# A change to a kernel

A Trainium2 kernel in raw Bass. Each change is traced through the code before it is run; then its result is given, and at the end why.

## The inputs

From the reference program:

~~~python
kernel_name = 'mk_rec_standalone_d1_rec_r8_511c1a'
~~~

The reference program's inputs, by name, type and shape:

~~~text
r_x_dense: float32 [512, 13]
r_x_sparse: int32 [512, 26]
L0_rec_emb_tables: float32 [26, 6250, 64]
L0_rec_w1: float32 [2002, 2002]
L0_rec_b1: float32 [2002]
L0_rec_w2: float32 [2002, 1]
L0_rec_b2: float32 [1]
~~~

## The kernel

This version passes the check below.

~~~python
from contextlib import ExitStack
import concourse.bass as bass
from concourse import mybir
ALU = mybir.AluOpType
ACT = mybir.ActivationFunctionType
AX = mybir.AxisListType
F32 = mybir.dt.float32
F32R = mybir.dt.float32r
I32 = mybir.dt.int32
U32 = mybir.dt.uint32
P = 128
BATCH, DENSE, FIELDS, VOCAB, K = 512, 13, 26, 6250, 64
PAIRS = FIELDS * (FIELDS - 1) // 2
HID = DENSE + FIELDS * K + PAIRS
BT = BATCH // P
ZT = FIELDS // 2
ROWS_G = FIELDS * FIELDS
HALF = FIELDS // 2
BLOCK_A = [9, 9, 7]
INNER = [n * HALF for n in BLOCK_A]
IT = len(BLOCK_A)
NT = ZT + IT
INNER_AT = [0, 0, DENSE]
ONES_AT = DENSE + INNER[-1]
KROWS = [P] * ZT + INNER[:-1] + [ONES_AT + 1]
CHUNKS = [[(0, 502), (502, 500)], [(1002, 500), (1502, 500)]]
HALF_AT = [0, 1002]
HALF_W = [1002, 1000]
HW = max(HALF_W)
RAW = 5
HL = 5
GROUPS = P // 4
PER_BANK = 4
ROUNDS = GROUPS // PER_BANK
AUX = 6
LEAD = 3
WARM = 20
PACED = 8
FETCH = 14
PIECES = ([(0, t, h) for t in range(ZT) for h in (0, 1)]
          + [(0, t, h) for h in (1, 0) for t in range(ZT, NT)]
          + [(1, t, 1) for t in range(NT)] + [(2, t, 0) for t in range(NT)])
PIECE = {key: n for n, key in enumerate(PIECES)}
CELLS = {(0, 0): {0: 0, 1: 4}, (0, 1): {0: 2},
         (1, 1): {1: 0, 2: 2, 3: 4},
         (2, 0): {2: 0, 3: 2}}
RINGED = [n for n, (ph, t, h) in enumerate(PIECES) if t < ZT]
def products(ph, t):
    return [("product", PIECE[ph, t, h], bt) for h in ((0, 1) if ph == 0 else (2 - ph,)) for bt in CELLS[ph, h]]
def inner_products(ph, h, bt):
    return [("product", PIECE[ph, t, h], bt) for t in range(ZT, NT)]
def mixed(a, b):
    out = []
    for n in range(max(len(a), len(b))):
        out += a[n:n + 1] + b[n:n + 1]
    return out
def make_steps():
    def gram(bt):
        return [("gram", bt, rnd) for rnd in range(ROUNDS)]
    todo = [("transpose", 0, 0)]
    for t in range(ZT - 1):
        p = products(0, t)
        todo += p[:1] + [("transpose", 0, t + 1)] + p[1:]
    p = products(0, ZT - 1)
    g = gram(0) + [("bounce", 0)] + gram(1) + [("bounce", 1)]
    w = [("split", n, (q,)) for n in IN_HALVES for q in (0, 1)]
    todo += [("constants",)] + g[:4] + p[:1] + g[4:7] + w[:1] + g[7:10] + w[1:2] + g[10:11] + w[2:3] + p[1:2]
    todo += g[11:13] + w[3:] + g[13:15] + [("inner", 0)] + g[15:] + p[2:]
    todo += inner_products(0, 1, 0)
    todo += mixed(inner_products(0, 0, 0), [("inner", 1), ("transpose", 1, 0)])
    todo += mixed(inner_products(0, 0, 1), [("transpose", 1, t) for t in (1, 2, 3)])
    for t in range(ZT - 4):
        p = products(1, t)
        todo += p[:-1] + [("transpose", 1, t + 4)] + p[-1:]
    p = [s for t in range(ZT - 4, ZT) for s in products(1, t)]
    for bt in (2, 3):
        g = gram(bt)
        for n in range(0, ROUNDS, 2):
            todo += [p.pop(0)] + g[n:n + 2]
        todo += [("bounce", bt)]
    todo += p[:4] + [("inner", 2)] + p[4:]
    todo += inner_products(1, 1, 1) + inner_products(1, 1, 2)[:1] + [("inner", 3)]
    todo += inner_products(1, 1, 2)[1:] + inner_products(1, 1, 3)
    todo += [s for t in range(ZT) for s in products(2, t)] + inner_products(2, 0, 2) + inner_products(2, 0, 3)
    steps, begun, split, loaded = [], 1 - LEAD, 0, 0
    left = [len(CELLS[ph, h]) for ph, t, h in PIECES]
    done = []
    for step in todo:
        if step[0] == "product":
            begun = max(begun, step[1])
        while True:
            if split in IN_HALVES and ("split", split, (1,)) in done:
                split += 1
            elif (split < min(begun + LEAD, len(PIECES) - 1) + 1 and (split < HL or left[split - HL] == 0)
                    and (split not in IN_HALVES or ("split", split, (1,)) in done)
                    and (split not in RINGED or RINGED.index(split) < loaded)):
                steps += [("split", split, (0, 1))]
                split += 1
            elif (loaded < len(RINGED) and RINGED[loaded] <= begun + FETCH
                  and (loaded < RAW or RINGED[loaded - RAW] < split)):
                steps.append(("load", loaded))
                loaded += 1
            else:
                break
        steps.append(step)
        if step[0] == "product":
            left[step[1]] -= 1
        done.append(step)
    return steps
IN_HALVES = [PIECE[0, t, 1] for t in (ZT, ZT + 1)]
STEPS = make_steps()
PRODUCTS = [s[1:] for s in STEPS if s[0] == "product"]
TRANSPOSES = [s[1:] for s in STEPS if s[0] == "transpose"]
W_SPLITS = [s for s in STEPS if s[0] == "split"]
SPLITS = [s for s in STEPS if s[0] in ("transpose", "inner")]
GRAMS = [s[1:] for s in STEPS if s[0] == "gram"]
AUX_USES = [[s for s in STEPS if s[0] in ("transpose", "gram") and s[2] % 2 == b] for b in range(2)]
COMPLETE = {}
for _k, (_n, _bt) in enumerate(PRODUCTS):
    if PIECES[_n][1] == NT - 1:
        COMPLETE[_k] = (PIECES[_n][0], CELLS[PIECES[_n][0], PIECES[_n][2]][_bt])
DRAINS = list(COMPLETE.values())
def split_count(bt, t):
    return SPLITS.index(("transpose", bt // 2, t) if t < ZT else ("inner", bt)) + 1
def w_split_count(n):
    return max(k for k, s in enumerate(W_SPLITS) if s[1] == n) + 1
def split_columns(n, qs):
    h = PIECES[n][2]
    return slice(CHUNKS[h][qs[0]][0] - HALF_AT[h], sum(CHUNKS[h][qs[-1]]) - HALF_AT[h])
def transposed_count(pair, t):
    return TRANSPOSES.index((pair, t)) + 1
def gram_count(bt, rnd):
    return GRAMS.index((bt, rnd)) + 1
def products_through(n):
    return max(k for k, p in enumerate(PRODUCTS) if p[0] == n) + 1
def build(nc, x_dense, x_sparse, emb, w1, b1, w2, b2, w_rows, out, gram_dram):
    with ExitStack() as ctx:
        def sb(name, shape, dt):
            return ctx.enter_context(nc.sbuf_tensor(name, shape, dt))
        def sem(name):
            return ctx.enter_context(nc.semaphore(name))
        x_idx = sb("x_idx", [P, BT, FIELDS], I32)
        field_base = sb("field_base", [P, BT, FIELDS], I32)
        wrap = sb("wrap", [P, BT, FIELDS], F32)
        wrapped = sb("wrapped", [P, BT, FIELDS], F32)
        row_idx = sb("row_idx", [P, BT, FIELDS], U32)
        w_row_idx = sb("w_row_idx", [P, IT], U32)
        dense = sb("dense", [P, BT, DENSE], F32)
        ones = sb("ones", [P, P], F32)
        ident = sb("ident", [P, P], F32)
        E = sb("E", [P, ZT, 2, 2, K], F32)
        ET = sb("ET", [P, GROUPS, 4, 32], F32)
        G = sb("G", [P, FIELDS, P], F32)
        x_in = sb("x_in", [P, BT, IT, P], F32)
        x_hi = sb("x_hi", [P, NT, BATCH], F32R)
        x_lo = sb("x_lo", [P, NT, BATCH], F32R)
        w_raw = sb("w_raw", [P, RAW, HW], F32)
        w_in = sb("w_in", [P, IT, HID], F32)
        w_hi = sb("w_hi", [P, HL, HW], F32R)
        w_lo = sb("w_lo", [P, HL, HW], F32R)
        w2_all = sb("w2_all", [P, HID], F32)
        b2_all = sb("b2_all", [P, 1], F32)
        parts = sb("parts", [P, BT, 4], F32)
        logit = sb("logit", [P, BT], F32)
        result = sb("result", [P, BT], F32)
        bank = [ctx.enter_context(nc.psum_tensor(f"bank{n}", [P, 512], F32)) for n in range(8)]
        idx_landed = sem("idx_landed")
        base_ready = sem("base_ready")
        idx_step = sem("idx_step")
        idx_ready = sem("idx_ready")
        w_row_idx_landed = sem("w_row_idx_landed")
        bias_landed = sem("bias_landed")
        consts_landed = sem("consts_landed")
        dense_landed = sem("dense_landed")
        ones_ready = sem("ones_ready")
        ident_ready = sem("ident_ready")
        et_pad_ready = sem("et_pad_ready")
        ones_row_ready = sem("ones_row_ready")
        w_in_landed = sem("w_in_landed")
        e_landed = [[sem(f"e_landed{t}_{r}") for r in range(2)] for t in range(ZT)]
        w_landed = [sem(f"w_landed{n}") for n in range(RAW)]
        dense_transposed = sem("dense_transposed")
        dense_copied = sem("dense_copied")
        e_transposed = sem("e_transposed")
        et0_ready = sem("et0_ready")
        et1_ready = sem("et1_ready")
        x_hi_ready = sem("x_hi_ready")
        x_split = sem("x_split")
        w_hi_ready = sem("w_hi_ready")
        w_split = sem("w_split")
        products_done = sem("products_done")
        cell_done = sem("cell_done")
        drained = sem("drained")
        gram_done = sem("gram_done")
        g_copied_act = sem("g_copied_act")
        g_copied_dve = sem("g_copied_dve")
        g_stored = sem("g_stored")
        x_in_landed = [sem(f"x_in_landed{bt}") for bt in range(BT)]
        logit_ready = sem("logit_ready")
        result_ready = sem("result_ready")
        out_stored = sem("out_stored")
        emb_rows = emb.rearrange("f v k -> (f v) k")
        z_rows = w1[DENSE:DENSE + FIELDS * K, :].rearrange("(t p) n -> t p n", p=P)
        def w_source(n):
            ph, t, h = PIECES[n]
            if t < ZT:
                return w_raw[0:P, RINGED.index(n) % RAW, 0:HALF_W[h]]
            return w_in[0:KROWS[t], t - ZT, HALF_AT[h]:HALF_AT[h] + HALF_W[h]]
        def w_parts(n):
            ph, t, h = PIECES[n]
            return (w_hi[0:KROWS[t], n % HL, 0:HALF_W[h]], w_lo[0:KROWS[t], n % HL, 0:HALF_W[h]])
        def x_parts(pair, t):
            b = slice(2 * pair * P, (2 * pair + 2) * P)
            return x_hi[:, t, b], x_lo[:, t, b]
        INNER_PARTS = [(KROWS[ZT], slice(0, IT - 1)), (KROWS[NT - 1], slice(IT - 1, IT))]
        def x_inner_parts(bt, rows, tiles):
            b = slice(bt * P, (bt + 1) * P)
            return [x[0:rows, ZT + tiles.start:ZT + tiles.stop, b] for x in (x_hi, x_lo)]
        def et_view(src, r, f):
            return src[64 * f:64 * f + 64, r * P:(r + 1) * P].rearrange("k (s g) -> k s g", s=4)
        def et_place(r, t, f):
            return ET[64 * r:64 * r + 64, :, :, 2 * t + f].rearrange("k g s -> k s g")
        def gram_view(src, s):
            v = src[32 * s:32 * s + FIELDS, 0:PER_BANK * 4 * FIELDS]
            return v.rearrange("i (g s j) -> i g s j", g=PER_BANK, s=4)[:, :, s, :]
        def gram_place(r, s, rnd):
            v = G[32 * r:32 * r + FIELDS, :, 32 * s + PER_BANK * rnd:32 * s + PER_BANK * (rnd + 1)]
            return v.rearrange("i j g -> i g j")
        block = ctx.enter_context(nc.Block())
        @block.sync
        def _(sp):
            sp.dma_start(x_idx[:], x_sparse.rearrange("(p t) f -> p t f", t=BT)).then_inc(idx_landed, 16)
            for step in STEPS:
                if step[0] == "load":
                    m = step[1]
                    ph, t, h = PIECES[RINGED[m]]
                    if 3 <= m < PACED:
                        sp.wait_ge(e_landed[(m - 3) // 2][(m - 3) % 2], 32)
                    if m >= RAW:
                        sp.wait_ge(w_split, w_split_count(RINGED[m - RAW]))
                    sp.dma_start(w_source(RINGED[m]), z_rows[t, :, HALF_AT[h]:HALF_AT[h] + HALF_W[h]])\
                      .then_inc(w_landed[m % RAW], 16)
                    if m == 2 * RAW:
                        sp.dma_start(w_in[ONES_AT:ONES_AT + 1, IT - 1, :], b1.rearrange("(a n) -> a n", a=1))\
                          .then_inc(bias_landed, 16)
                if step[0] == "constants":
                    sp.dma_start(w2_all[:], w2.rearrange("n o -> (o n)").partition_broadcast(P))\
                      .then_inc(consts_landed, 16)
                    sp.dma_start(b2_all[:], b2.partition_broadcast(P)).then_inc(consts_landed, 16)
                if step[0] == "bounce":
                    bt = step[1]
                    r = bt % 2
                    sp.wait_ge(g_copied_act, gram_count(bt, ROUNDS - 1))
                    sp.wait_ge(g_copied_dve, gram_count(bt, ROUNDS - 1))
                    sp.dma_start(gram_dram[bt].rearrange("(i j) b -> i j b", i=FIELDS), G[32 * r:32 * r + FIELDS])\
                      .then_inc(g_stored, 16)
                    sp.wait_ge(g_stored, 16 * (bt + 1))
                    if bt == 0:
                        sp.wait_ge(ones_row_ready, 1)
                    a0 = 0
                    for m, n in enumerate(BLOCK_A):
                        flat = gram_dram[bt, (FIELDS + 1) * a0:(FIELDS + 1) * (a0 + n), :]
                        sp.dma_start(x_in[INNER_AT[m]:INNER_AT[m] + INNER[m], bt, m, :],
                                     flat.rearrange("(a d) b -> a d b", a=n)[:, 1:1 + HALF, :])\
                          .then_inc(x_in_landed[bt], 16)
                        a0 += n
            sp.wait_ge(result_ready, 1)
            sp.dma_start(out.rearrange("(p t) o -> p (t o)", t=BT), result[:]).then_inc(out_stored, 16)
            sp.wait_ge(out_stored, 16)
        @block.gpsimd
        def _(pool):
            nc.gpsimd.iota(field_base[:], [[0, BT], [VOCAB, FIELDS]], base=0, channel_multiplier=0)\
              .then_inc(base_ready, 1)
            nc.gpsimd.memset(ones[:], 1.0).then_inc(ones_ready, 1)
            nc.gpsimd.memset(ET[:, :, :, FIELDS:32], 0.0).then_inc(et_pad_ready, 1)
            pool.wait_ge(ones_ready, 1)
            nc.gpsimd.affine_select(out=ident[:], in_=ones[:], compare_op=ALU.is_equal, fill=0.0, base=0,
                                    pattern=[[-1, P]], channel_multiplier=1).then_inc(ident_ready, 1)
            pool.wait_ge(idx_ready, 1)
            for pair in range(2):
                for t in range(ZT):
                    if pair == 1:
                        pool.wait_ge(e_transposed, transposed_count(0, t))
                    for r in range(2):
                        for f in range(2):
                            at = row_idx[:, 2 * pair + r, 2 * t + f:2 * t + f + 1]
                            nc.gpsimd.indirect_dma_start(
                                out=E[:, t, r, f, :], out_offset=None, in_=emb_rows,
                                in_offset=bass.IndirectOffsetOnAxis(ap=at, axis=0)).then_inc(e_landed[t][r], 16)
                if pair == 0:
                    pool.wait_ge(w_row_idx_landed, 16)
                    for m in range(IT):
                        n = INNER_AT[m] + INNER[m]
                        nc.gpsimd.indirect_dma_start(
                            out=w_in[0:n, m, :], out_offset=None, in_=w1,
                            in_offset=bass.IndirectOffsetOnAxis(ap=w_row_idx[0:n, m:m + 1], axis=0))\
                          .then_inc(w_in_landed, 16)
        @block.scalar
        def _(act):
            act.dma_start(dense[:], x_dense.rearrange("(p t) d -> p t d", t=BT))\
               .then_inc(dense_landed, 16)
            act.dma_start(w_row_idx[:], w_rows).then_inc(w_row_idx_landed, 16)
            act.wait_ge(dense_transposed, 1)
            nc.scalar.copy(x_in[0:DENSE, :, IT - 1, :],
                           bank[AUX][0:DENSE, :].rearrange("p (a b) -> p a b", a=BT)).then_inc(dense_copied, 1)
            for step in STEPS:
                if step[0] == "split":
                    n, qs = step[1:]
                    if PIECES[n][1] < ZT:
                        m = RINGED.index(n)
                        act.wait_ge(w_landed[m % RAW], 16 * (m // RAW + 1))
                    else:
                        act.wait_ge(w_in_landed, 16 * IT)
                        act.wait_ge(bias_landed, 16)
                    if n >= HL:
                        act.wait_ge(products_done, products_through(n - HL))
                    cols = split_columns(n, qs)
                    nc.scalar.copy(w_parts(n)[0][:, cols], w_source(n)[:, cols]).then_inc(w_hi_ready, 1)
                if step[0] == "transpose":
                    pair, t = step[1:]
                    src = bank[AUX + t % 2]
                    act.wait_ge(e_transposed, transposed_count(pair, t))
                    nc.scalar.copy(x_parts(pair, t)[0], src[:, 0:2 * P]).then_inc(x_hi_ready, 1)
                    if pair == 1:
                        act.wait_ge(gram_done, gram_count(1, ROUNDS - 1))
                    for r in ((0,), (0, 1))[pair]:
                        for f in range(2):
                            last = nc.scalar.copy(et_place(r, t, f), et_view(src, r, f))
                    last.then_inc(et0_ready, 1)
                if step[0] == "gram":
                    bt, rnd = step[1:]
                    act.wait_ge(gram_done, gram_count(bt, rnd))
                    if bt >= 2:
                        act.wait_ge(g_stored, 16 * (bt - 1))
                    for s in (0, 1):
                        last = nc.scalar.copy(gram_place(bt % 2, s, rnd), gram_view(bank[AUX + rnd % 2], s))
                    last.then_inc(g_copied_act, 1)
                if step[0] == "inner":
                    bt = step[1]
                    act.wait_ge(x_in_landed[bt], 16 * IT)
                    if bt == 0:
                        act.wait_ge(dense_copied, 1)
                        act.wait_ge(ones_row_ready, 1)
                    for rows, tiles in INNER_PARTS:
                        last = nc.scalar.copy(x_inner_parts(bt, rows, tiles)[0], x_in[0:rows, bt, tiles, :])
                    last.then_inc(x_hi_ready, 1)
            act.wait_ge(logit_ready, 1)
            act.wait_ge(consts_landed, 32)
            nc.scalar.activation(result[:], logit[:], ACT.Sigmoid, bias=b2_all[:, 0:1]).then_inc(result_ready, 1)
        @block.vector
        def _(dve):
            dve.wait_ge(idx_landed, 16)
            nc.vector.tensor_scalar(wrap[:], x_idx[:], 0.0, float(VOCAB), ALU.is_lt, ALU.mult).then_inc(idx_step, 1)
            dve.wait_ge(idx_step, 1)
            nc.vector.scalar_tensor_tensor(out=wrapped[:], in0=x_idx[:], scalar=float(VOCAB - 1), in1=wrap[:],
                                           op0=ALU.min, op1=ALU.add).then_inc(idx_step, 1)
            dve.wait_ge(idx_step, 2)
            dve.wait_ge(base_ready, 1)
            nc.vector.scalar_tensor_tensor(out=row_idx[:], in0=wrapped[:], scalar=0.0, in1=field_base[:],
                                           op0=ALU.max, op1=ALU.add).then_inc(idx_ready, 1)
            nc.vector.memset(x_in[96:ONES_AT + 1, :, IT - 1, :], 1.0).then_inc(ones_row_ready, 1)
            for step in STEPS:
                if step[0] == "split":
                    n, qs = step[1:]
                    dve.wait_ge(w_hi_ready, W_SPLITS.index(step) + 1)
                    cols = split_columns(n, qs)
                    hi, lo = [w[:, cols] for w in w_parts(n)]
                    nc.vector.tensor_tensor(lo, w_source(n)[:, cols], hi.bitcast(F32), ALU.subtract).then_inc(w_split, 1)
                if step[0] == "transpose":
                    pair, t = step[1:]
                    dve.wait_ge(x_hi_ready, SPLITS.index(step) + 1)
                    dve.wait_ge(et0_ready, transposed_count(pair, t))
                    hi, lo = x_parts(pair, t)
                    nc.vector.tensor_tensor(lo, bank[AUX + t % 2][:, 0:2 * P], hi.bitcast(F32), ALU.subtract)\
                      .then_inc(x_split, 1)
                    if pair == 0:
                        for f in range(2):
                            last = nc.vector.tensor_copy(et_place(1, t, f), et_view(bank[AUX + t % 2], 1, f))
                        last.then_inc(et1_ready, 1)
                if step[0] == "gram":
                    bt, rnd = step[1:]
                    dve.wait_ge(gram_done, gram_count(bt, rnd))
                    if bt >= 2:
                        dve.wait_ge(g_stored, 16 * (bt - 1))
                    for s in (2, 3):
                        last = nc.vector.tensor_copy(gram_place(bt % 2, s, rnd), gram_view(bank[AUX + rnd % 2], s))
                    last.then_inc(g_copied_dve, 1)
                if step[0] == "inner":
                    bt = step[1]
                    dve.wait_ge(x_hi_ready, SPLITS.index(step) + 1)
                    for rows, tiles in INNER_PARTS:
                        hi, lo = x_inner_parts(bt, rows, tiles)
                        last = nc.vector.tensor_tensor(lo, x_in[0:rows, bt, tiles, :], hi.bitcast(F32), ALU.subtract)
                    last.then_inc(x_split, 1)
                if step[0] == "product" and PIECES[step[1]][1] == NT - 1:
                    n, bt = step[1:]
                    ph, t, h = PIECES[n]
                    if (ph, CELLS[ph, h][bt]) == DRAINS[0]:
                        dve.wait_ge(consts_landed, 32)
                    for q, (at, width) in enumerate(CHUNKS[h]):
                        if q == 0:
                            dve.wait_ge(cell_done, DRAINS.index((ph, CELLS[ph, h][bt])) + 1)
                        else:
                            dve.wait_ge(products_done, PRODUCTS.index((n, bt)) + 1)
                        cell = bank[CELLS[ph, h][bt] + q][:, 0:width]
                        nc.vector.scalar_tensor_tensor(
                            out=cell, in0=cell, scalar=0.0, in1=w2_all[:, at:at + width], op0=ALU.max,
                            op1=ALU.mult, accum_out=parts[:, bt, 2 * h + q:2 * h + q + 1]).then_inc(drained, 1)
            dve.wait_ge(drained, 2 * len(DRAINS))
            nc.vector.tensor_reduce(logit[:], parts[:], AX.X, ALU.add).then_inc(logit_ready, 1)
        @block.tensor
        def _(pe):
            pe.wait_ge(ident_ready, 1)
            pe.wait_ge(dense_landed, 16)
            for bt in range(BT):
                last = nc.tensor.transpose(bank[AUX][0:DENSE, bt * P:(bt + 1) * P], dense[:, bt, :], ident[:])
            last.then_inc(dense_transposed, 1)
            for n in range(WARM):
                nc.tensor.matmul(bank[0][:, 0:P], ident[:], ones[:], start=True, stop=True)
            def wait_aux(step):
                uses = AUX_USES[step[2] % 2]
                n = uses.index(step)
                if n == 0:
                    if step[2] % 2 == 0:
                        pe.wait_ge(dense_copied, 1)
                elif uses[n - 1][0] == "transpose":
                    pair, t = uses[n - 1][1:]
                    if pair == 0:
                        pe.wait_ge(et1_ready, transposed_count(pair, t))
                    else:
                        pe.wait_ge(x_split, split_count(2 * pair, t))
                else:
                    pe.wait_ge(g_copied_act, gram_count(*uses[n - 1][1:]))
                    pe.wait_ge(g_copied_dve, gram_count(*uses[n - 1][1:]))
            for step in STEPS:
                if step[0] == "transpose":
                    pair, t = step[1:]
                    wait_aux(step)
                    for r in range(2):
                        pe.wait_ge(e_landed[t][r], 32 * (pair + 1))
                        last = nc.tensor.transpose(bank[AUX + t % 2][:, r * P:(r + 1) * P],
                                                   E[:, t, r, :, :].rearrange("p f k -> p (f k)"), ident[:])
                    last.then_inc(e_transposed, 1)
                if step[0] == "gram":
                    bt, rnd = step[1:]
                    r = bt % 2
                    wait_aux(step)
                    if rnd == 0:
                        if bt == 1:
                            pe.wait_ge(et1_ready, ZT)
                        else:
                            pe.wait_ge(et0_ready, ZT * (bt // 2 + 1))
                        if bt == 0:
                            pe.wait_ge(et_pad_ready, 1)
                    for q in range(PER_BANK):
                        e = ET[64 * r:64 * r + 64, PER_BANK * rnd + q]
                        last = nc.tensor.matmul(
                            bank[AUX + rnd % 2][:, q * 4 * FIELDS:(q + 1) * 4 * FIELDS],
                            e.rearrange("k s f -> k (s f)"), e[:, :, 0:FIELDS], start=True, stop=True)
                    last.then_inc(gram_done, 1)
                if step[0] == "product":
                    n, bt = step[1:]
                    ph, t, h = PIECES[n]
                    b0 = CELLS[ph, h][bt]
                    pe.wait_ge(w_split, w_split_count(n))
                    pe.wait_ge(x_split, split_count(bt, t))
                    if t == 0 and ph > 0:
                        pe.wait_ge(drained, 2 * (DRAINS.index((ph - 1, b0)) + 1))
                    hi, lo = w_parts(n)
                    xh = x_hi[0:KROWS[t], t, bt * P:(bt + 1) * P]
                    xl = x_lo[0:KROWS[t], t, bt * P:(bt + 1) * P]
                    for q, (at, width) in enumerate(CHUNKS[h]):
                        for m, (x, w) in enumerate(((xh, hi), (xh, lo), (xl, hi))):
                            cols = slice(at - HALF_AT[h], at - HALF_AT[h] + width)
                            last = nc.tensor.matmul(bank[b0 + q][:, 0:width], x, w[:, cols],
                                                    start=(t == 0 and m == 0), stop=(t == NT - 1 and m == 2))
                        if q == 0 and t == NT - 1:
                            last.then_inc(cell_done, 1)
                    last.then_inc(products_done, 1)
def kernel(r_x_dense, r_x_sparse, L0_rec_emb_tables, L0_rec_w1, L0_rec_b1, L0_rec_w2, L0_rec_b2):
    import numpy as np
    import concourse.bacc as bacc
    from concourse.bass_utils import run_bass_kernel_spmd
    triu = {}
    for i in range(FIELDS):
        for j in range(i + 1, FIELDS):
            triu[i, j] = DENSE + FIELDS * K + len(triu)
    w_rows = np.zeros((P, IT), np.uint32)
    w_rows[0:DENSE, IT - 1] = np.arange(DENSE)
    a0 = 0
    for m, n in enumerate(BLOCK_A):
        for a in range(n):
            for d in range(HALF):
                i, j = divmod((FIELDS + 1) * (a0 + a) + d + 1, FIELDS)
                w_rows[INNER_AT[m] + a * HALF + d, m] = triu[min(i, j), max(i, j)]
        a0 += n
    arrays = {
        "x_dense": np.ascontiguousarray(r_x_dense), "x_sparse": np.ascontiguousarray(r_x_sparse),
        "emb": np.ascontiguousarray(L0_rec_emb_tables), "w1": np.ascontiguousarray(L0_rec_w1),
        "b1": np.ascontiguousarray(L0_rec_b1), "w2": np.ascontiguousarray(L0_rec_w2),
        "b2": np.ascontiguousarray(L0_rec_b2), "w_rows": w_rows,
    }
    nc = bacc.Bacc("TRN2", target_bir_lowering=False, num_devices=1)
    args = [nc.dram_tensor(name, a.shape, mybir.dt.from_np(a.dtype), kind="ExternalInput").ap()
            for name, a in arrays.items()]
    out = nc.dram_tensor("out", (BATCH, 1), F32, kind="ExternalOutput").ap()
    gram_dram = nc.dram_tensor("gram_dram", (BT, ROWS_G, P), F32, kind="Internal").ap()
    build(nc, *args, out, gram_dram)
    return run_bass_kernel_spmd(nc, [arrays], core_ids=[0]).results[0]["out"]
~~~

## The check

Each version is built for the chip and then run in the instruction-level simulator with its race detector on. The run must end, and the outputs must be finite and agree with the reference within bounds. A version can fail by a data race, a semaphore race, a deadlock, NaN or inf, wrong values, a read of memory that it has not written, or a refusal by the build. The simulator fills memory that was never written with NaN and refuses most reads of bytes that still belong to an earlier tile.

## Change 1, to the kernel above

~~~diff
--- before.py
+++ after.py
@@ -57,21 +57,24 @@
 def make_steps():
     def gram(bt):
         return [("gram", bt, rnd) for rnd in range(ROUNDS)]
-    todo = [("transpose", 0, 0)]
-    for t in range(ZT - 1):
-        p = products(0, t)
-        todo += p[:1] + [("transpose", 0, t + 1)] + p[1:]
-    p = products(0, ZT - 1)
+    def first(t, h, bt):
+        return ("product", PIECE[0, t, h], bt)
+    todo = [("transpose", 0, 0), first(0, 0, 0), first(0, 1, 0), ("transpose", 0, 1), ("transpose", 1, 0)]
+    for t in range(1, ZT - 1):
+        todo += [first(t, 0, 0), ("transpose", 0, t + 1), first(t - 1, 0, 1), ("transpose", 1, t), first(t, 1, 0)]
+    t = ZT - 1
+    p = [first(t, 0, 0), first(t - 1, 0, 1), first(t, 1, 0), first(t, 0, 1)]
     g = gram(0) + [("bounce", 0)] + gram(1) + [("bounce", 1)]
     w = [("split", n, (q,)) for n in IN_HALVES for q in (0, 1)]
-    todo += [("constants",)] + g[:4] + p[:1] + g[4:7] + w[:1] + g[7:10] + w[1:2] + g[10:11] + w[2:3] + p[1:2]
-    todo += g[11:13] + w[3:] + g[13:15] + [("inner", 0)] + g[15:] + p[2:]
+    todo += [("constants",)] + p[:1] + g[:4] + [("transpose", 1, t)] + p[1:2] + g[4:7] + w[:1] + g[7:10] + w[1:2]
+    todo += g[10:11] + w[2:3] + p[2:3] + g[11:13] + w[3:] + g[13:15] + [("inner", 0)] + g[15:] + p[3:]
     todo += inner_products(0, 1, 0)
-    todo += mixed(inner_products(0, 0, 0), [("inner", 1), ("transpose", 1, 0)])
-    todo += mixed(inner_products(0, 0, 1), [("transpose", 1, t) for t in (1, 2, 3)])
+    todo += mixed(inner_products(0, 0, 0), [("inner", 1), ("transpose", 2, 0), ("transpose", 3, 0)])
+    for t in (1, 2, 3):
+        todo += inner_products(0, 0, 1)[t - 1:t] + [("transpose", 2, t), ("transpose", 3, t)]
     for t in range(ZT - 4):
         p = products(1, t)
-        todo += p[:-1] + [("transpose", 1, t + 4)] + p[-1:]
+        todo += p[:1] + [("transpose", 2, t + 4)] + p[1:2] + [("transpose", 3, t + 4)] + p[2:]
     p = [s for t in range(ZT - 4, ZT) for s in products(1, t)]
     for bt in (2, 3):
         g = gram(bt)
@@ -114,21 +117,28 @@
 W_SPLITS = [s for s in STEPS if s[0] == "split"]
 SPLITS = [s for s in STEPS if s[0] in ("transpose", "inner")]
 GRAMS = [s[1:] for s in STEPS if s[0] == "gram"]
-AUX_USES = [[s for s in STEPS if s[0] in ("transpose", "gram") and s[2] % 2 == b] for b in range(2)]
+GATHERS = TRANSPOSES
+AUX_USES = [s for s in STEPS if s[0] in ("transpose", "gram")]
 COMPLETE = {}
 for _k, (_n, _bt) in enumerate(PRODUCTS):
     if PIECES[_n][1] == NT - 1:
         COMPLETE[_k] = (PIECES[_n][0], CELLS[PIECES[_n][0], PIECES[_n][2]][_bt])
 DRAINS = list(COMPLETE.values())
 def split_count(bt, t):
-    return SPLITS.index(("transpose", bt // 2, t) if t < ZT else ("inner", bt)) + 1
+    return SPLITS.index(("transpose", bt, t) if t < ZT else ("inner", bt)) + 1
 def w_split_count(n):
     return max(k for k, s in enumerate(W_SPLITS) if s[1] == n) + 1
 def split_columns(n, qs):
     h = PIECES[n][2]
     return slice(CHUNKS[h][qs[0]][0] - HALF_AT[h], sum(CHUNKS[h][qs[-1]]) - HALF_AT[h])
-def transposed_count(pair, t):
-    return TRANSPOSES.index((pair, t)) + 1
+def transposed_count(bt, t):
+    return TRANSPOSES.index((bt, t)) + 1
+def et_count(bt, t):
+    by_dve = [s for s in TRANSPOSES if s[0] == 1]
+    by_act = [s for s in TRANSPOSES if s[0] != 1]
+    return (by_dve if bt == 1 else by_act).index((bt, t)) + 1
+def aux(step):
+    return AUX + AUX_USES.index(step) % 2
 def gram_count(bt, rnd):
     return GRAMS.index((bt, rnd)) + 1
 def products_through(n):
@@ -182,8 +192,8 @@
         dense_transposed = sem("dense_transposed")
         dense_copied = sem("dense_copied")
         e_transposed = sem("e_transposed")
-        et0_ready = sem("et0_ready")
-        et1_ready = sem("et1_ready")
+        et_ready_act = sem("et_ready_act")
+        et_ready_dve = sem("et_ready_dve")
         x_hi_ready = sem("x_hi_ready")
         x_split = sem("x_split")
         w_hi_ready = sem("w_hi_ready")
@@ -209,15 +219,15 @@
         def w_parts(n):
             ph, t, h = PIECES[n]
             return (w_hi[0:KROWS[t], n % HL, 0:HALF_W[h]], w_lo[0:KROWS[t], n % HL, 0:HALF_W[h]])
-        def x_parts(pair, t):
-            b = slice(2 * pair * P, (2 * pair + 2) * P)
+        def x_parts(bt, t):
+            b = slice(bt * P, (bt + 1) * P)
             return x_hi[:, t, b], x_lo[:, t, b]
         INNER_PARTS = [(KROWS[ZT], slice(0, IT - 1)), (KROWS[NT - 1], slice(IT - 1, IT))]
         def x_inner_parts(bt, rows, tiles):
             b = slice(bt * P, (bt + 1) * P)
             return [x[0:rows, ZT + tiles.start:ZT + tiles.stop, b] for x in (x_hi, x_lo)]
-        def et_view(src, r, f):
-            return src[64 * f:64 * f + 64, r * P:(r + 1) * P].rearrange("k (s g) -> k s g", s=4)
+        def et_view(src, f):
+            return src[64 * f:64 * f + 64, 0:P].rearrange("k (s g) -> k s g", s=4)
         def et_place(r, t, f):
             return ET[64 * r:64 * r + 64, :, :, 2 * t + f].rearrange("k g s -> k s g")
         def gram_view(src, s):
@@ -235,7 +245,8 @@
                     m = step[1]
                     ph, t, h = PIECES[RINGED[m]]
                     if 3 <= m < PACED:
-                        sp.wait_ge(e_landed[(m - 3) // 2][(m - 3) % 2], 32)
+                        bt, t = GATHERS[m - 3]
+                        sp.wait_ge(e_landed[t][bt], 32)
                     if m >= RAW:
                         sp.wait_ge(w_split, w_split_count(RINGED[m - RAW]))
                     sp.dma_start(w_source(RINGED[m]), z_rows[t, :, HALF_AT[h]:HALF_AT[h] + HALF_W[h]])\
@@ -277,17 +288,15 @@
             nc.gpsimd.affine_select(out=ident[:], in_=ones[:], compare_op=ALU.is_equal, fill=0.0, base=0,
                                     pattern=[[-1, P]], channel_multiplier=1).then_inc(ident_ready, 1)
             pool.wait_ge(idx_ready, 1)
-            for pair in range(2):
-                for t in range(ZT):
-                    if pair == 1:
-                        pool.wait_ge(e_transposed, transposed_count(0, t))
-                    for r in range(2):
-                        for f in range(2):
-                            at = row_idx[:, 2 * pair + r, 2 * t + f:2 * t + f + 1]
-                            nc.gpsimd.indirect_dma_start(
-                                out=E[:, t, r, f, :], out_offset=None, in_=emb_rows,
-                                in_offset=bass.IndirectOffsetOnAxis(ap=at, axis=0)).then_inc(e_landed[t][r], 16)
-                if pair == 0:
+            for k, (bt, t) in enumerate(GATHERS):
+                if bt >= 2:
+                    pool.wait_ge(e_transposed, transposed_count(bt - 2, t))
+                for f in range(2):
+                    at = row_idx[:, bt, 2 * t + f:2 * t + f + 1]
+                    nc.gpsimd.indirect_dma_start(
+                        out=E[:, t, bt % 2, f, :], out_offset=None, in_=emb_rows,
+                        in_offset=bass.IndirectOffsetOnAxis(ap=at, axis=0)).then_inc(e_landed[t][bt % 2], 16)
+                if k == 2 * ZT - 1:
                     pool.wait_ge(w_row_idx_landed, 16)
                     for m in range(IT):
                         n = INNER_AT[m] + INNER[m]
@@ -317,23 +326,23 @@
                     cols = split_columns(n, qs)
                     nc.scalar.copy(w_parts(n)[0][:, cols], w_source(n)[:, cols]).then_inc(w_hi_ready, 1)
                 if step[0] == "transpose":
-                    pair, t = step[1:]
-                    src = bank[AUX + t % 2]
-                    act.wait_ge(e_transposed, transposed_count(pair, t))
-                    nc.scalar.copy(x_parts(pair, t)[0], src[:, 0:2 * P]).then_inc(x_hi_ready, 1)
-                    if pair == 1:
-                        act.wait_ge(gram_done, gram_count(1, ROUNDS - 1))
-                    for r in ((0,), (0, 1))[pair]:
+                    bt, t = step[1:]
+                    src = bank[aux(step)]
+                    act.wait_ge(e_transposed, transposed_count(bt, t))
+                    nc.scalar.copy(x_parts(bt, t)[0], src[:, 0:P]).then_inc(x_hi_ready, 1)
+                    if bt != 1:
+                        if bt >= 2:
+                            act.wait_ge(gram_done, gram_count(bt - 2, ROUNDS - 1))
                         for f in range(2):
-                            last = nc.scalar.copy(et_place(r, t, f), et_view(src, r, f))
-                    last.then_inc(et0_ready, 1)
+                            last = nc.scalar.copy(et_place(bt % 2, t, f), et_view(src, f))
+                        last.then_inc(et_ready_act, 1)
                 if step[0] == "gram":
                     bt, rnd = step[1:]
                     act.wait_ge(gram_done, gram_count(bt, rnd))
                     if bt >= 2:
                         act.wait_ge(g_stored, 16 * (bt - 1))
                     for s in (0, 1):
-                        last = nc.scalar.copy(gram_place(bt % 2, s, rnd), gram_view(bank[AUX + rnd % 2], s))
+                        last = nc.scalar.copy(gram_place(bt % 2, s, rnd), gram_view(bank[aux(step)], s))
                     last.then_inc(g_copied_act, 1)
                 if step[0] == "inner":
                     bt = step[1]
@@ -367,23 +376,22 @@
                     hi, lo = [w[:, cols] for w in w_parts(n)]
                     nc.vector.tensor_tensor(lo, w_source(n)[:, cols], hi.bitcast(F32), ALU.subtract).then_inc(w_split, 1)
                 if step[0] == "transpose":
-                    pair, t = step[1:]
+                    bt, t = step[1:]
+                    src = bank[aux(step)]
                     dve.wait_ge(x_hi_ready, SPLITS.index(step) + 1)
-                    dve.wait_ge(et0_ready, transposed_count(pair, t))
-                    hi, lo = x_parts(pair, t)
-                    nc.vector.tensor_tensor(lo, bank[AUX + t % 2][:, 0:2 * P], hi.bitcast(F32), ALU.subtract)\
-                      .then_inc(x_split, 1)
-                    if pair == 0:
+                    hi, lo = x_parts(bt, t)
+                    nc.vector.tensor_tensor(lo, src[:, 0:P], hi.bitcast(F32), ALU.subtract).then_inc(x_split, 1)
+                    if bt == 1:
                         for f in range(2):
-                            last = nc.vector.tensor_copy(et_place(1, t, f), et_view(bank[AUX + t % 2], 1, f))
-                        last.then_inc(et1_ready, 1)
+                            last = nc.vector.tensor_copy(et_place(1, t, f), et_view(src, f))
+                        last.then_inc(et_ready_dve, 1)
                 if step[0] == "gram":
                     bt, rnd = step[1:]
                     dve.wait_ge(gram_done, gram_count(bt, rnd))
                     if bt >= 2:
                         dve.wait_ge(g_stored, 16 * (bt - 1))
                     for s in (2, 3):
-                        last = nc.vector.tensor_copy(gram_place(bt % 2, s, rnd), gram_view(bank[AUX + rnd % 2], s))
+                        last = nc.vector.tensor_copy(gram_place(bt % 2, s, rnd), gram_view(bank[aux(step)], s))
                     last.then_inc(g_copied_dve, 1)
                 if step[0] == "inner":
                     bt = step[1]
@@ -418,44 +426,37 @@
             for n in range(WARM):
                 nc.tensor.matmul(bank[0][:, 0:P], ident[:], ones[:], start=True, stop=True)
             def wait_aux(step):
-                uses = AUX_USES[step[2] % 2]
-                n = uses.index(step)
-                if n == 0:
-                    if step[2] % 2 == 0:
-                        pe.wait_ge(dense_copied, 1)
-                elif uses[n - 1][0] == "transpose":
-                    pair, t = uses[n - 1][1:]
-                    if pair == 0:
-                        pe.wait_ge(et1_ready, transposed_count(pair, t))
-                    else:
-                        pe.wait_ge(x_split, split_count(2 * pair, t))
+                n = AUX_USES.index(step) - 2
+                if n == -2:
+                    pe.wait_ge(dense_copied, 1)
+                if n < 0:
+                    return
+                kind, bt, k = AUX_USES[n]
+                if kind == "gram":
+                    pe.wait_ge(g_copied_act, gram_count(bt, k))
+                    pe.wait_ge(g_copied_dve, gram_count(bt, k))
                 else:
-                    pe.wait_ge(g_copied_act, gram_count(*uses[n - 1][1:]))
-                    pe.wait_ge(g_copied_dve, gram_count(*uses[n - 1][1:]))
+                    pe.wait_ge(x_split, split_count(bt, k))
+                    pe.wait_ge(et_ready_dve if bt == 1 else et_ready_act, et_count(bt, k))
             for step in STEPS:
                 if step[0] == "transpose":
-                    pair, t = step[1:]
+                    bt, t = step[1:]
+                    pe.wait_ge(e_landed[t][bt % 2], 32 * (bt // 2 + 1))
                     wait_aux(step)
-                    for r in range(2):
-                        pe.wait_ge(e_landed[t][r], 32 * (pair + 1))
-                        last = nc.tensor.transpose(bank[AUX + t % 2][:, r * P:(r + 1) * P],
-                                                   E[:, t, r, :, :].rearrange("p f k -> p (f k)"), ident[:])
-                    last.then_inc(e_transposed, 1)
+                    nc.tensor.transpose(bank[aux(step)][:, 0:P], E[:, t, bt % 2, :, :].rearrange("p f k -> p (f k)"),
+                                        ident[:]).then_inc(e_transposed, 1)
                 if step[0] == "gram":
                     bt, rnd = step[1:]
                     r = bt % 2
                     wait_aux(step)
                     if rnd == 0:
-                        if bt == 1:
-                            pe.wait_ge(et1_ready, ZT)
-                        else:
-                            pe.wait_ge(et0_ready, ZT * (bt // 2 + 1))
+                        pe.wait_ge(et_ready_dve if bt == 1 else et_ready_act, et_count(bt, ZT - 1))
                         if bt == 0:
                             pe.wait_ge(et_pad_ready, 1)
                     for q in range(PER_BANK):
                         e = ET[64 * r:64 * r + 64, PER_BANK * rnd + q]
                         last = nc.tensor.matmul(
-                            bank[AUX + rnd % 2][:, q * 4 * FIELDS:(q + 1) * 4 * FIELDS],
+                            bank[aux(step)][:, q * 4 * FIELDS:(q + 1) * 4 * FIELDS],
                             e.rearrange("k s f -> k (s f)"), e[:, :, 0:FIELDS], start=True, stop=True)
                     last.then_inc(gram_done, 1)
                 if step[0] == "product":
~~~

### Trace

1. The diff, in order.
   - `make_steps`: `todo` has one transpose per (bt, t) instead of per (pair, t). The phase-0 products are reordered, with bt 1 delayed.
   - Counts: `AUX_USES` becomes one list, `aux(step)` alternates banks 6 and 7, and `et_count` and `GATHERS` are new.
   - Semaphores: `et0_ready` and `et1_ready` become `et_ready_act` and `et_ready_dve`.
   - `x_parts` shrinks to 128 columns, and `et_view` drops its `r` and takes columns `0:P`.
   - Sync: pacing waits use `GATHERS[m - 3]`.
   - Pool: gathers follow `GATHERS`, and the `w_in` gathers come after k = 25.
   - Scalar: transpose copies are per bt, and ET copies happen only for bt 0, 2, 3.
   - Vector: the subtraction is per bt, ET copies happen only for bt 1, and the wait on `et0_ready` is gone.
   - Tensor: `wait_aux`, the transposes, the gram waits and the banks change.

2. Step list: is every product after its transpose, and is every product present? The start is T(0,0), (0,0,0)/bt0, (0,1)/bt0, T(0,1), T(1,0). Trip t = 1 gives (1,0)/bt0, T(0,2), (0,0)/bt1, T(1,1), (1,1)/bt0. Trip t = 6 uses T(0,6) from trip 5 and T(1,5) from trip 5. Trip 11 emits T(0,12), (10,0)/bt1, T(1,11), (11,1)/bt0. The tail holds (12,0)/bt0, T(1,12), (11,0)/bt1, (12,1)/bt0, and (12,0)/bt1 last. All 39 are present and in dependency order.

3. Weight ring: can a delayed bt 1 product block a split that an earlier product needs? Piece 2t needs slot 2t−5, which is (t−3, h=1), finished in trip t−3. Piece 2t+1 needs piece 2t−4 = (t−2, h=0), whose bt 1 product comes in trip t−1. Piece 27 needs 22 = (11,0), whose bt 1 product `p[1:2]` precedes `w[2:3]`. Scalar's `products_through(n - HL)` reads that same order. No cycle.

4. Gathers: the first 26 entries of `TRANSPOSES` are bt 0 and 1, so `k == 2 * ZT - 1` falls after the last of them, the same place relative to the second batch. Each `e_landed[t][bt % 2]` gets two increments of 16, and PE waits for the full 32, or 64 for bt ≥ 2. The second pair is issued only after `transposed_count(bt - 2, t)`, which follows PE's wait for 32. No increment of the second batch can fill the first. The pacing entries for m = 3..7 are (0,0), (0,1), (1,0), (0,2), (1,1), all with bt below 2, so the `bt` index is legal.

5. ET reuse: Scalar waits for `gram_count(bt - 2, ROUNDS - 1)` before overwriting. T(2,0) stands after both gram groups, so that wait is satisfiable. `et_count` for the gram of bt 3 is its position among the Scalar-written transposes. With bt 2 and 3 alternating from position 14, (3,12) is 39, and the order is the one Scalar executes. PE reads ET only after that. Closed.

6. Banks 6 and 7 against PE writes: `wait_aux` takes the use two back. For use 0 it waits `dense_copied`; use 1 is bank 7, never used before. After a transpose it waits both `x_split` and the matching ET semaphore; after a gram it waits both copy semaphores. `x_split` implies the `x_hi` copy, because DVE waited for `x_hi_ready`. PE cannot overwrite a bank still being read.

7. Can Scalar and Vector be in one bank at once? For T(0,0), bank 6, Scalar runs `nc.scalar.copy(x_parts(bt, t)[0], src[:, 0:P]).then_inc(x_hi_ready, 1)` and then, since `bt != 1`, two copies from `et_view(src, f)`: partitions 0–63 and 64–127 of bank 6. Only the second increments `et_ready_act`.

8. Vector for the same step: `dve.wait_ge(x_hi_ready, SPLITS.index(step) + 1)`, here 1, then `nc.vector.tensor_tensor(lo, src[:, 0:P], ...)` over all 128 partitions of bank 6. The increment to 1 comes when the first Scalar copy ends, exactly when Scalar starts its ET copies. The earlier version also had `dve.wait_ge(et0_ready, transposed_count(pair, t))`, which let Vector in only after Scalar's last ET copy; it has no replacement.

9. Does another line order them? Scalar takes no Vector semaphore between `x_hi_ready` and the ET copies for bt 0. For bt 2 and 3 it waits only for old grams. Vector takes no `et_ready_act` anywhere; only PE does, in `wait_aux` and before the gram. Nothing orders the two reads.

10. Do the footprints share a quadrant? Scalar's f = 0 covers quadrants 0 and 1, f = 1 covers 2 and 3; Vector covers all four. Both are reads. The Trainium skill's page on PSUM states that two different engines accessing one bank in one 32-partition quadrant together raise a collision, a Scalar read against a Vector read included, and that colliding readers mostly get wrong data. The data hazard is absent, but the bank conflict is present.

11. Comparison with the gram step: Scalar takes s = 0, 1 (partitions from 0 and 32) and Vector s = 2, 3 (from 64 and 96), so those concurrent reads use different quadrants. For bt 1 only Vector makes ET copies, after Scalar's `x_hi` copy, so that transpose is also clean. The overlap is in bt 0, 2 and 3: 39 steps.

12. Remaining places: `inner_products(0, 0, 1)[t - 1:t]` for t = 1..3 covers its three entries. The drain and `cell_done` lines are untouched. No new operand changes engine or memory.

13. Weighing: counts, rings, gathers and bank reuse close, and no deadlock appears. The open fault is the unordered Scalar and Vector reading of one aux bank after `x_hi_ready`, met at the first transpose. The residual doubt is whether the check counts two reads as a bank conflict. The forecast is a PSUM bank conflict.

Verdict before the run: it fails with a data race (chance of passing: 24 in 100).

### Result

The version failed with a data race.

~~~text
PsumBankConflict: PSUM bank conflict (core 0): DVE READ(bank6) and the earlier Activation READ(bank6) both use PSUM bank 6, partitions 0-31, and nothing orders them: the earlier instruction is Activation instruction #7 and engine DVE is only synchronized with Activation instructions through #6.
Prior Instruction I-560 : ACT TensorCopy out=[dt.float32@ET_set:[[4096, 64], [32, 4], [128, 32]]] in=[dt.float32@bank6_set:[[512, 64], [1, 128]]] 
Current Instruction I-1113 : DVE TensorTensor wait:S[x_hi_ready]>=1 out=[dt.float32r@x_lo_set:[[8192, 128], [1, 128]]] in=[dt.float32@bank6_set:[[512, 128], [1, 128]], dt.float32@x_hi_set:[[8192, 128], [1, 128]]] op=AluOpType.subtract  update:S[x_split]++1
~~~

## Trying a fix

Steps 8 to 10 found this fault. Vector's `x_lo` subtraction I-1113 waits only for `x_hi_ready` >= 1, Activation instruction #6, while #7 (I-560), the `f = 0` ET copy, reads bank 6, partitions 0-31. Every transpose with `bt != 1` needs Vector to wait for its `et_ready_act` count.

~~~diff
--- before.py
+++ after.py
@@ -380,4 +380,6 @@
                     src = bank[aux(step)]
                     dve.wait_ge(x_hi_ready, SPLITS.index(step) + 1)
+                    if bt != 1:
+                        dve.wait_ge(et_ready_act, et_count(bt, t))
                     hi, lo = x_parts(bt, t)
                     nc.vector.tensor_tensor(lo, src[:, 0:P], hi.bitcast(F32), ALU.subtract).then_inc(x_split, 1)
~~~

`et_ready_act` rises after Scalar's last ET copy, so Vector enters the bank after both copies for `bt` 0, 2 and 3; `bt` 1 has no such Scalar copy. The count follows Scalar's own order. The new risk is a deadlock: Scalar's copies for `bt >= 2` wait for grams whose Vector work stands earlier in `STEPS`, so no cycle closes. A second fault hidden by the early stop remains possible, but the banks, rings and gathers recount cleanly. Chance of passing: 91 in 100.

The patched version gave wrong values.

~~~text
output 0 (512, 1): relative error 6.634e-02 (under 2e-2 is asked for); farthest at (308, 0): 0.834682285785675 for 0.45164239406585693
~~~

### A second try, on top of the first

The first fault is gone: the added wait on `et_ready_act` cleared the bank conflict, and another fault that it hid now shows, relative error 6.634e-02 with no race. In Sync's load step, `ph, t, h = PIECES[RINGED[m]]` names the weight tile. Change 1's `bt, t = GATHERS[m - 3]` then rebinds `t` before the DMA reads `z_rows[t, :, ...]`. For m = 3 to 7 the pieces have t = 1, 2, 2, 3, 3, but the gathers give 0, 1, 0, 2, 1, so five slots receive rows of other tiles. The shapes and counts stay right, so only the values show it. A repair must leave `t` alone; separate names keep the paced wait on the same semaphore. No other added line rebinds a name that its step still needs.

~~~diff
--- before.py
+++ after.py
@@ -246,6 +246,6 @@
                     ph, t, h = PIECES[RINGED[m]]
                     if 3 <= m < PACED:
-                        bt, t = GATHERS[m - 3]
-                        sp.wait_ge(e_landed[t][bt], 32)
+                        gather_bt, gather_t = GATHERS[m - 3]
+                        sp.wait_ge(e_landed[gather_t][gather_bt], 32)
                     if m >= RAW:
                         sp.wait_ge(w_split, w_split_count(RINGED[m - RAW]))
~~~

The five paced loads take tiles 1, 2, 2, 3, 3 again, matching the pieces that the products multiply. The wait still names the same gather, so counts, order and memory do not move, and the preceding run ended without a race. The risk is a further value error behind this one; the product list, ET copies, gathers and aux banks recount correctly, so that risk is small. Chance of passing: 97 in 100.

The patched version passed the check.

The last run confirms both patches together: order and values pass the check (not run on a chip). They cure both faults. Try 1 restores, for `bt != 1`, the order of Scalar's ET reads before Vector's subtraction that the deleted wait gave. Its "the banks, rings and gathers recount cleanly" was false: five ring loads read rows of the wrong tile.

## Why change 1 failed

The deciding rule is on the Trainium skill's PSUM page and in the message: two engines may not use one bank and quadrant together, reads included. The original kernel was protected by `dve.wait_ge(et0_ready, transposed_count(pair, t))`, which the change deleted. Per that page, overlapping reads on the chip raise `PSUM_COLLISION` and mostly return wrong data, so the changed kernel would be at fault on a chip whenever they overlap (not run).

The second fault has a rule of Python: unpacking into a name rebinds it for the later lines of the same function, until it is assigned again. The original pacing line assigned nothing, so the tile index from `PIECES` reached the DMA source intact. No semaphore or race rule sees this, because the transfer keeps its shape, destination and order.

The trace in hindsight. Steps 7 to 10 decided the first failure; the message settles step 13's doubt whether two reads count.

Step 13 is false in "The open fault is the unordered Scalar and Vector reading": there is a second one. For the same reason its "counts, rings, gathers and bank reuse close" is false for the ring, whose five paced loads read the wrong rows. Step 4 checked only that the index `bt` is legal, not that the same unpacking replaces `t` for the load below it. The run with only the wait restored gave wrong values, and the patched version, which differs from it only in the renamed pair, passed.

To carry over. When a change removes a wait between two engines that use one PSUM bank, list every read and write that each can still make once the remaining semaphore fires, because even two reads of one bank and quadrant collide when they overlap. In a rewritten wait, check whether unpacking rebinds a name used below.
